# A change to a kernel

A Trainium2 kernel in raw Bass. Each change is traced through the code before it is run; then its result is given, and at the end why.

## The inputs

From the reference program:

~~~python
kernel_name = 'mk_gnn_ffn_d2_gnn_r32_6ed72a'
~~~

The reference program's inputs, by name, type and shape:

~~~text
x: float32 [3125, 256]
src: int32 [50000]
dst: int32 [50000]
edge_attr_3: float32 [50000, 3]
edge_type_64: int32 [50000]
L0_gnn_query_emb: float32 [256]
L0_gnn_Wq: float32 [256, 256]
L0_gnn_bq: float32 [256]
L0_gnn_Wk: float32 [256, 256]
L0_gnn_bk: float32 [256]
L0_gnn_Wv: float32 [256, 256]
L0_gnn_bv: float32 [256]
L0_gnn_rel_w: float32 [64, 64]
L0_gnn_Wo: float32 [256, 256]
L0_gnn_bo: float32 [256]
L0_gnn_gamma: float32 [256]
L0_gnn_beta: float32 [256]
L0_ffn_attention_mask: float32 [8, 1, 1, 128]
L0_ffn_wr: float32 [256, 1]
L0_ffn_br: float32 [1]
L0_ffn_w1: float32 [256, 1024]
L0_ffn_b1: float32 [1024]
L0_ffn_w2: float32 [1024, 256]
L0_ffn_b2: float32 [256]
L1_gnn_lin_src_w0: float32 [64, 64]
L1_gnn_lin_src_w1: float32 [64, 64]
L1_gnn_lin_dst_w0: float32 [64, 64]
L1_gnn_lin_dst_w1: float32 [64, 64]
L1_gnn_tp1_w00: float32 [64, 64]
L1_gnn_tp1_w11: float32 [64, 64]
L1_gnn_tp1_w01: float32 [64, 64]
L1_gnn_tp1_w10: float32 [64, 64]
L1_gnn_tp2_w00: float32 [64, 64]
L1_gnn_tp2_w11: float32 [64, 64]
L1_gnn_tp2_w01: float32 [64, 64]
L1_gnn_tp2_w10: float32 [64, 64]
L1_gnn_lin_hidden_w0: float32 [64, 64]
L1_gnn_lin_hidden_w1: float32 [64, 64]
L1_gnn_lin_scalar_w: float32 [64, 64]
L1_ffn_Wr: float32 [256, 8]
L1_ffn_W1s: float32 [256, 1024]
L1_ffn_b1s: float32 [1024]
L1_ffn_W2s: float32 [1024, 256]
L1_ffn_b2s: float32 [256]
L1_ffn_W1p: float32 [8, 256, 1024]
L1_ffn_b1p: float32 [8, 1024]
L1_ffn_W2p: float32 [8, 1024, 256]
L1_ffn_b2p: float32 [8, 256]
~~~

## The kernel

This version passes the check below. Parts that the changes do not touch are left out, as marked.

~~~python
from contextlib import ExitStack
import numpy as np
import concourse.bass as bass
from concourse import mybir
ALU = mybir.AluOpType
ACT = mybir.ActivationFunctionType
F32 = mybir.dt.float32
BF16 = mybir.dt.bfloat16
I32 = mybir.dt.int32
U32 = mybir.dt.uint32
AX = mybir.AxisListType
ENGINE = mybir.EngineType
# ... lines 13 to 23 left out
U = 4
T = -(-((E + NT * (EP - 1)) // EP) // (2 * U)) * 2 * U
STEPS = T // U
# ... lines 27 to 41 left out
CT = 128 // H
CS = CT // U
NC = T // CT
# ... lines 45 to 69 left out
def build_constants(nc, m):
    with ExitStack() as ctx:
# ... lines 72 to 78 left out
        def _(pool):
            ch = Chain(pool, s_made)
            ch(pool.memset(m.ones[:, :], 1.0))
            ch(pool.iota(iota_i[:, :], pattern=[[1, 128]], base=0, channel_multiplier=0))
            ch(pool.iota(part_i[:, :], pattern=[[0, 1]], base=0, channel_multiplier=1))
            ch(pool.memset(m.ident[:, :], 0.0))
            ch(pool.affine_select(out=m.ident[:, :], in_=m.ident[:, :], compare_op=ALU.not_equal, fill=1.0,
                                  base=0, pattern=[[-1, 128]], channel_multiplier=1))
            ch(pool.affine_select(out=m.before[:, :], in_=m.ones[:, :], compare_op=ALU.is_gt, fill=0.0,
                                  base=0, pattern=[[-1, 128]], channel_multiplier=1))
            ch(pool.affine_select(out=m.after[:, :], in_=m.ones[:, :], compare_op=ALU.is_gt, fill=0.0,
                                  base=0, pattern=[[1, 128]], channel_multiplier=-1))
        @block.vector
        def _(dve):
            ch = Chain(dve, s_cast)
            dve.wait_ge(s_made, 7)
            ch(dve.tensor_copy(m.iota[:, :], iota_i[:, :]))
            ch(dve.tensor_copy(m.part[:, :], part_i[:, :]))
@stage
def build_sort(nc, m, a, x_room, rows, vec, half):
# ... lines 99 to 107 left out
    with ExitStack() as ctx:
        sem = Sems(nc, ctx)
        def sb(name, shape, dt=F32):
            return ctx.enter_context(nc.sbuf_tensor(f"o_{name}", shape, dt))
        def ps(name, parts=128):
            return ctx.enter_context(nc.psum_tensor(f"o_{name}", [parts, 512], F32))
# ... lines 114 to 140 left out
        earlier = [sb(f"earlier{b}", [EP, U]) for b in range(2)]
# ... lines 142 to 210 left out
        def _(sp):
# ... lines 212 to 231 left out
            sp.dma_start(w_vk[:, :, 0:D], half(a["L0_gnn_Wv"])).then_inc(s_w, 16)
            sp.dma_start(w_vk[:, :, D:2 * D], half(a["L0_gnn_Wk"])).then_inc(s_w, 16)
            sp.dma_start(w_q[:, :, :], half(a["L0_gnn_Wq"])).then_inc(s_w, 16)
# ... lines 235 to 330 left out
        def _(pe):
            def turn_rows(to, x):
                for b in range(NB):
                    last = pe.transpose(to[0:BT, b * EP:(b + 1) * EP], x[:, b * BT:(b + 1) * BT], m.ident[:, :])
# ... lines 335 to 371 left out
            pe.transpose(ps_q[0:P, 128:128 + NH], hist_t[:, :], m.ident[0:NH, 0:NH]).then_inc(s_sum, 1)
            pe.wait_ge(s_pre, HIST)
            pe.matmul(ps_q[0:P, 192:192 + NH], m.ones[0:P, 0:P], hist[:, :], start=True, stop=True)
            pe.matmul(ps_q[0:P, 256:256 + NH], m.after[0:P, 0:P], hist[:, :], start=True, stop=True
                      ).then_inc(s_sum, 1)
            pe.wait_ge(s_turned, 2)
            for s in range(-1, ST):
# ... lines 379 to 390 left out
                if j is not None:
# ... lines 392 to 394 left out
                    for k in range(2):
                        last = pe.transpose(ps_t[:, k * 128:k * 128 + P], m.h[:, j, k * 128:(k + 1) * 128],
                                            m.ident[0:P, 0:P])
# ... lines 398 to 411 left out
        def _(dve):
# ... lines 413 to 433 left out
            def hot(s, b):
                dve.tensor_tensor(lo_hot[b][:, :, :], m.iota[:, None, 0:P].to_broadcast([EP, U, P]),
                                  lo[:, U * s:U * s + U, None].to_broadcast([EP, U, P]), ALU.is_equal
                                  ).then_inc(s_hot, 1)
            for s in range(ST):
                if s % PART == 0:
                    ts = slice(U * s, U * (s + PART))
                    dve.tensor_tensor(hi_hot[:, ts, :], m.iota[:, None, 0:NH].to_broadcast([EP, U * PART, NH]),
# ... lines 442 to 457 left out
            ch(dve.tensor_tensor_scan(tile_end[:, :], m.ones[0:P, 0:NH], tiles_f[:, :], 0.0, ALU.mult, ALU.add))
# ... lines 459 to 462 left out
            def prepare(s):
# ... lines 464 to 472 left out
                for u in range(U):
                    last = dve.scalar_tensor_tensor(junk[:, u, :], row[r][:, u * EP:(u + 1) * EP],
                                                    dst_f[:, U * s + u:U * s + u + 1], m.before[:, :],
                                                    ALU.is_equal, ALU.mult, accum_out=earlier[b][:, u:u + 1])
                last.then_inc(s_rank, 1)
            def add_counts(s):
# ... lines 479 to 483 left out
                before = run[1 - b][:, U - 1, :] if s else start[:, :]
                dve.tensor_tensor(run[b][:, :, :], ps_cnt[0:P, 0:U * NH].rearrange("p (u n) -> p u n", n=NH),
                                  before[:, None, :].to_broadcast([P, U, NH]), ALU.add).then_inc(s_run, 1)
# ... lines 487 to 498 left out
            def number_tiles():
# ... lines 500 to 502 left out
                ch(dve.tensor_tensor(number[:, :], number[:, :], m.iota[0:STEPS, 0:U], ALU.add))
# ... lines 504 to 577 left out
def build_reload(nc, m, a):
# ... lines 579 to 586 left out
    with ExitStack() as ctx:
        sem = Sems(nc, ctx)
        def sb(name, shape, dt=F32):
            return ctx.enter_context(nc.sbuf_tensor(f"r_{name}", shape, dt))
# ... lines 591 to 600 left out
        ps_k = ctx.enter_context(nc.psum_tensor("r_psk", [128, 2 * D], F32))
# ... lines 602 to 631 left out
        def _(pe):
            i64 = m.ident[0:64, 0:64]
# ... lines 634 to 658 left out
            for half in range(2):
                to, rows = ps_k[:, half * D:(half + 1) * D], half * 128
                for k in range(3):
                    at = PADS - k
                    pe.matmul(to, pick[:, at + rows:at + rows + 128], fill[:, at:at + D], start=k == 0, stop=False)
                last = pe.matmul(to, pick_x[:, rows:rows + 128], fill_x[:, :], start=False, stop=True)
            last.then_inc(s_tr, 1)
        @block.vector
        def _(dve):
# ... lines 668 to 670 left out
            ch(dve.tensor_copy(pick[:, 64 + PADS:64 + PADS + 190:3], m.ident[0:64, 0:64]))
            ch(dve.tensor_copy(pick_x[:, 0:64], m.ident[0:64, 0:64]))
# ... lines 673 to 701 left out
def build_links(nc, m):
    W = NC * 128
    with ExitStack() as ctx:
        sem = Sems(nc, ctx)
        def sb(name, shape, dt=F32):
            return ctx.enter_context(nc.sbuf_tensor(f"k_{name}", shape, dt))
        dst4 = sb("dst4", [EP, T, H])
        dt = sb("dt", [128, NC, 128])
        ends = sb("ends", [128, NC, 2, H])
# ... lines 711 to 716 left out
        ps_r = ctx.enter_context(nc.psum_tensor("k_psr", [STEPS, 2 * U * EP], F32))
        ps_e = ctx.enter_context(nc.psum_tensor("k_pse", [H, 1024], F32))
        AT_LO, AT_HS = 2 * T, 2 * T + NC
        s_ch = sem("k_ch")
# ... lines 721 to 726 left out
        def _(dve):
            ch = Chain(dve, s_ch)
            ch(dve.tensor_copy(dst4[:, :, :], m.rec[:, 0:T, R_DST:R_DST + 1].to_broadcast([EP, T, H])))
            marks["dst4"] = ch.n
            ch(dve.tensor_reduce(m.hsel[:, :], m.ident.rearrange("p (t h) -> p h t", h=H), AX.X, ALU.add))
            ch(dve.tensor_reduce(m.tsel[:, :], m.ident.rearrange("p (t h) -> p t h", h=H), AX.X, ALU.add))
            ch(dve.tensor_copy(last[:, :], m.ident[:, 127:128].to_broadcast([EP, H])))
# ... lines 734 to 736 left out
            ch(dve.tensor_tensor(ends[:, :, :, :], dt[:, :, 0::127, None].to_broadcast([128, NC, 2, H]),
                                 m.hsel[:, None, None, :].to_broadcast([128, NC, 2, H]), ALU.mult))
            marks["ends"] = ch.n
            row = dt.rearrange("p c e -> p (c e)")
            ch(dve.tensor_tensor(m.cut[:, 1:W], row[:, 1:W], row[:, 0:W - 1], ALU.not_equal))
            ch(dve.memset(m.cut[:, 0:W + 1:128], 0.0))
            marks["cut"] = ch.n
            dve.wait_ge(s_pe, 3)
            ch(dve.tensor_copy(flat[:, 0:AT_HS + 128], ps_e[:, 0:AT_HS + 128]))
            first, end = flat[:, 0:T], flat[:, T:2 * T]
            ch(dve.tensor_copy(m.hsel_t[:, :], flat[:, AT_HS:AT_HS + 128]))
            ch(dve.memset(joined[:, :], 0.0))
            ch(dve.tensor_tensor(joined[:, 1:T], first[:, 1:T], end[:, 0:T - 1], ALU.is_equal))
            ch(dve.tensor_tensor(single[:, :], first, end, ALU.is_equal))
            for side in range(2):
                nxt = joined[:, side:side + T]
                ch(dve.tensor_tensor(m.link[:, side, :], single[:, :], nxt, ALU.mult))
                ch(dve.tensor_scalar(m.link[:, side, :], m.link[:, side, :], 1.0, BIG, ALU.subtract, ALU.mult))
                ch(dve.tensor_scalar(m.link[:, 2 + side, :], nxt, 1.0, BIG, ALU.subtract, ALU.mult))
            ch(dve.memset(m.cross[:, :, :], 0.0))
            ch(dve.tensor_copy(m.cross[:, 0, 1:NC], flat[:, AT_LO:AT_LO + NC - 1]))
            ch(dve.tensor_copy(m.cross[:, 1, 1:NC], joined[:, CT:T:CT]))
        @block.tensor
        def _(pe):
            for k, field in enumerate((R_LO, R_TYPE)):
                for u in range(U):
                    last_ = pe.transpose(ps_r[:, (k * U + u) * EP:(k * U + u + 1) * EP], m.rec[:, u:T:U, field],
                                         m.ident[:, :])
            last_.then_inc(s_pe, 1)
            pe.wait_ge(s_ch, marks["dst4"])
            for c in range(NC):
                last_ = pe.transpose(ps_d[:, c * 128:(c + 1) * 128],
                                     dst4[:, c * CT:(c + 1) * CT, :].rearrange("p t h -> p (t h)"), m.ident[:, :])
            last_.then_inc(s_pe, 1)
            pe.wait_ge(s_ch, marks["ends"])
            for side in range(2):
                for c in range(NC):
                    pe.matmul(ps_e[:, side * T + c * CT:side * T + (c + 1) * CT], ends[:, c, side, :], m.tsel[:, :],
                              start=True, stop=True)
            pe.matmul(ps_e[:, AT_LO:AT_LO + NC], last[:, :], m.rec[:, CT - 1:T:CT, R_LO], start=True, stop=True)
            pe.transpose(ps_e[:, AT_HS:AT_HS + 128], m.hsel[:, :], m.ident[:, :]).then_inc(s_pe, 1)
        @block.scalar
        def _(act):
            act.wait_ge(s_pe, 1)
            act.activation(turned[:, :], ps_r[:, :], ACT.Copy).then_inc(s_act, 1)
            act.wait_ge(s_ch, marks["cut"])
            act.activation(m.cut[:, :], m.cut[:, :], ACT.Copy, scale=-BIG).then_inc(s_act, 1)
        @block.sync
        def _(sp):
            sp.wait_ge(s_act, 1)
            sp.dma_start(m.rows_d[:, :], turned[:, :]).then_inc(s_out, 16)
            sp.wait_ge(s_out, 16)
@stage
def build_attention(nc, m, room):
    W = U * EP
    HW = HD + 1
    R = 3
    with ExitStack() as ctx:
        sem = Sems(nc, ctx)
        used = [0]
        def sb(name, shape, dt=F32):
            return ctx.enter_context(nc.sbuf_tensor(f"a_{name}", shape, dt))
        def part(n):
            used[0] += n
            return room[:, used[0] - n:used[0]]
        strip = sb("strip", [EP, LANE_STEPS * U, PLACES + 1, D])
        rowb = [sb(f"row{r}", [128, 2 * W], BF16) for r in range(R)]
        ht = [sb(f"ht{b}", [128, 2 * W], BF16) for b in range(2)]
        kmod = part(U * D).rearrange("p (u d) -> p u d", u=U)
        hot = [part(U * P).rearrange("p (u n) -> p u n", u=U) for _ in range(2)]
        msg = [part(U * H * HW).rearrange("p (u h d) -> p u h d", u=U, h=H) for _ in range(2)]
        both = part(256)
        bwd, fwd = both[:, 0:128], both[:, 128:256]
        turned, top = part(128), part(128)
        ends = part(2 * H).rearrange("p (c h) -> p c h", c=2)
        mine = part(2 * CT).rearrange("p (c t) -> p c t", c=2)
        cc = part(2)
        fac = part(H)[0:P, :]
        sc = [part(CT * H).rearrange("p (t h) -> p t h", h=H) for _ in range(3)]
        reach = part(CT + 1)[0:H, :]
        over = part(P)[0:H, :]
        back = part(CT + 1)[0:H, :]
        carry = part(2 * CT)[0:H, :].rearrange("h (c t) -> h c t", c=2)
        drop = part(1)[0:H, :]
# ... lines 821 to 826 stand in the diff
        ps_i, ps_f, ps_m = ps_c[:, 192:192 + 2 * CT], ps_c[0:P, 256:256 + H], ps_c[:, 384:512]
        s_row = [sem(f"a_row{r}") for r in range(R)]
        s_kv = [sem(f"a_kv{r}") for r in range(R)]
        s_go = sem("a_go")
        s_ht = sem("a_ht")
        s_q = sem("a_q")
        s_rel = sem("a_rel")
        s_kmod = sem("a_kmod")
        s_prod = sem("a_prod")
        s_sum = sem("a_sum")
        s_hot = sem("a_hot")
        s_wv = sem("a_wv")
        s_mm = sem("a_mm")
        s_add = sem("a_add")
        s_scaled = sem("a_scaled")
        s_link = sem("a_link")
        s_ch = sem("a_ch")
        s_w = sem("a_w")
        s_fac = sem("a_fac")
        s_kept = [sem(f"a_kept{b}") for b in range(2)]
        block = ctx.enter_context(nc.Block())
        LINKS, CHAIN = 5, 18
        KEEP = LAG + R
        (XS, FWD, BWD, ENDS, FIRST, REACH, BACK, LEFT, RIGHT, MINE, DROP, OVER, DIAG, CC, FWD_L, BWD_R, TOP, LESS
         ) = range(1, CHAIN + 1)
        def added(s, u):
            return 1 + s * U + u
        def lanes(s):
            return slice(s % LANE_STEPS * U, s % LANE_STEPS * U + U), s // LANE_STEPS % PLACES
        def node_tiles(s, engine):
            return node_tiles_of(nc, m, s, engine)
        @block.gpsimd
        def _(pool):
            for s in range(STEPS):
                if s >= LANE_STEPS:
                    pool.wait_ge(s_kmod, s - LANE_STEPS + 1)
                    pool.sem_inc(s_go, 1)
                behind = s - LANE_STEPS * (PLACES - 1)
                if behind >= 0:
                    pool.wait_ge(s_wv, behind + 1)
                    pool.sem_inc(s_go, 1)
                lane, place = lanes(s)
                for u in range(U):
                    t = s * U + u
                    pool.indirect_dma_start(
                        out=strip[:, lane.start + u, place:place + 2, :].rearrange("p a d -> p (a d)"), out_offset=None,
                        in_=m.kv_d[:, :], in_offset=bass.IndirectOffsetOnAxis(ap=m.src[:, t:t + 1], axis=0)
                        ).then_inc(s_kv[s % R], 16)
        @block.sync
        def _(sp):
            for s in range(STEPS + KEEP):
                if s < STEPS:
                    if s >= R:
                        sp.wait_ge(s_ht, s - R + 1)
                    sp.dma_start(rowb[s % R][:, :], m.rows_d[s:s + 1, :].to_broadcast([128, 2 * W])
                                 ).then_inc(s_row[s % R], 16)
                v = s - KEEP
                if v >= 0:
                    sp.wait_ge(s_hot, v + 1)
                    sp.dma_start(m.hot_d[v], hot[v % 2]).then_inc(s_kept[v % 2], 16)
            for b in range(2):
                sp.wait_ge(s_kept[b], 16 * len(range(b, STEPS, 2)))
        @block.scalar
        def _(act):
            def weighted(s):
                c, k, b = s // CS, s % CS, s % 2
                lane, place = lanes(s)
                w = sc[c % 3]
                if s >= 2:
                    act.wait_ge(s_mm, U * (s - 1))
                act.wait_ge(s_w, c + 1)
                for u in range(U):
                    for h in range(H):
                        act.activation(msg[b][:, u, h, 0:HD], strip[:, lane.start + u, place, h * HD:(h + 1) * HD],
                                       ACT.Copy, scale=w[:, k * U + u, h:h + 1])
                act.activation(msg[b][:, :, :, HD], w[:, k * U:k * U + U, :], ACT.Copy).then_inc(s_wv, 1)
            for now in range(STEPS + LAG):
                c = now // CS - 1
                if now % CS == 1 and 0 <= c < NC:
                    act.wait_ge(s_link, LINKS * c + 4)
                    act.activation(fac[:, :], ps_f[:, :], ACT.Exp).then_inc(s_fac, 1)
                if now >= LAG:
                    weighted(now - LAG)
                if now % CS == 1 and 0 <= c < NC:
                    act.wait_ge(s_ch, CHAIN * c + LESS)
                    act.activation(sc[c % 3][:, :, :], sc[c % 3][:, :, :], ACT.Exp).then_inc(s_w, 1)
        @block.tensor
        def _(pe):
            def queries(s):
                b = s % 2
                pe.wait_ge(s_ht, s + 1)
                tiles = node_tiles(s, ENGINE.PE)
                if s >= 2:
                    pe.wait_ge(s_prod, s - 1)
                for u, j in enumerate(tiles):
                    for k in range(3):
                        last = pe.matmul(ps_q[b][:, u, :], ht[b][0:P, u * EP:(u + 1) * EP], m.q[:, j, k, :],
                                         start=k == 0, stop=k == 2)
                last.then_inc(s_q, 1)
            def relations(s):
                if s >= 1:
                    pe.wait_ge(s_kmod, s)
                for u in range(U):
                    for k in range(3):
# ... lines 931 to 936 stand in the diff
                    pe.wait_ge(s_hot, s + 1)
                    pe.wait_ge(s_wv, s + 1)
                for u in (2 * half, 2 * half + 1):
                    pe.wait_ge(s_add, added(s, u) - 1)
                    pe.matmul(ps_v[u % 2][:, 0:H * HW], hot[b][:, u, :],
                              msg[b][:, u, :, :].rearrange("p h d -> p (h d)"), start=True, stop=True
                              ).then_inc(s_mm, 1)
            def turn_scores(c):
                pe.wait_ge(s_sum, CS * (c + 1))
                pe.transpose(ps_x, sc[c % 3].rearrange("p t h -> p (t h)"), m.ident[:, :]).then_inc(s_link, 1)
            def gather_ends(c):
                pe.wait_ge(s_ch, CHAIN * c + ENDS)
                for side in range(2):
                    last = pe.matmul(ps_e[:, side * CT:(side + 1) * CT], ends[:, side, :], m.tsel[:, :],
                                     start=True, stop=True)
                last.then_inc(s_link, 1)
            def spread_carry(c):
                pe.wait_ge(s_ch, CHAIN * c + RIGHT)
                pe.matmul(ps_i, m.hsel_t[:, :], carry.rearrange("h c t -> h (c t)"), start=True, stop=True
                          ).then_inc(s_link, 1)
            def spread_drop(c):
                pe.wait_ge(s_ch, CHAIN * c + DIAG)
                pe.matmul(ps_f, over[:, :], diag[:, :], start=True, stop=True).then_inc(s_link, 1)
            def turn_top(c):
                pe.wait_ge(s_ch, CHAIN * c + TOP)
                pe.wait_ge(s_fac, c + 1)
                pe.transpose(ps_m, top, m.ident[:, :]).then_inc(s_link, 1)
            queries(0)
            relations(0)
            for now in range(STEPS + LAG + 1):
                c, k, v = now // CS - 1, now % CS, now - LAG - 1
                if k == 0 and 0 <= c < NC:
# ... lines 969 to 986 stand in the diff
        def _(dve):
            def make(s):
                dve.wait_ge(s_row[s % R], 16 * (s // R) + 16)
                if s >= 2:
                    dve.wait_ge(s_rel, s - 1)
                dve.tensor_scalar(ht[s % 2][:, :], rowb[s % R][:, :], m.part[:, 0:1], None, ALU.is_equal
                                  ).then_inc(s_ht, 1)
            def modify(s):
                lane, place = lanes(s)
                dve.wait_ge(s_kv[s % R], 16 * U * (s // R) + 16 * U)
                dve.wait_ge(s_rel, s + 1)
                if s:
                    dve.wait_ge(s_sum, s)
                dve.tensor_tensor(kmod.rearrange("p u (h d) -> p u h d", h=H),
                                  strip[:, lane, place + 1, :].rearrange("p u (h d) -> p u h d", h=H),
                                  ps_r[:, 0:U, None, :].to_broadcast([EP, U, H, HD]), ALU.add).then_inc(s_kmod, 1)
            def multiply(s):
                dve.wait_ge(s_q, s + 1)
                dve.wait_ge(s_kmod, s + 1)
                dve.tensor_tensor(kmod[:, :, :], kmod[:, :, :], ps_q[s % 2][:, :, :], ALU.mult).then_inc(s_prod, 1)
            def total(s):
                dve.wait_ge(s_prod, s + 1)
                k = s % CS
                dve.tensor_reduce(sc[s // CS % 3][:, k * U:k * U + U, :].rearrange("p u h -> p (u h)"),
                                  kmod.rearrange("p u (h d) -> p (u h) d", h=H), AX.X, ALU.add).then_inc(s_sum, 1)
            def one_hot(s):
                if s >= 2:
                    dve.wait_ge(s_mm, U * (s - 1))
                    dve.wait_ge(s_kept[s % 2], 16 * (s // 2))
                dve.tensor_tensor(hot[s % 2][:, :, :], m.iota[:, None, 0:P].to_broadcast([EP, U, P]),
                                  m.rec[:, s * U:s * U + U, R_LO:R_LO + 1].to_broadcast([EP, U, P]), ALU.is_equal
                                  ).then_inc(s_hot, 1)
            def add(s, u, tiles):
                if s < 0:
                    return
                dve.wait_ge(s_mm, s * U + u + 1)
                dve.wait_ge(s_add, added(s, u))
                if u == 0 and s >= CS and s % CS == 0:
                    dve.wait_ge(s_scaled, s // CS)
                agg = m.agg[:, tiles[u], :, :].rearrange("p h d -> p (h d)")
                dve.tensor_tensor(agg, agg, ps_v[u % 2][:, 0:H * HW], ALU.add).then_inc(s_add, 1)
            def rescale(c):
                j = nc.values_load_multi_w_load_instructions(
                    m.node_tile[0:1, c * CT - 1:c * CT], engines=[ENGINE.DVE], min_val=0, max_val=NT - 1,
                    skip_runtime_bounds_check_because="the sort writes the least of the group's number and NT - 1")[1][0]
                dve.wait_ge(s_fac, c + 1)
                dve.wait_ge(s_add, added(c * CS, 0))
                dve.tensor_tensor(m.agg[:, j, :, :], m.agg[:, j, :, :], fac[:, :, None].to_broadcast([P, H, HW]),
                                  ALU.mult).then_inc(s_scaled, 1)
            def chain(c, n):
                return s_ch, CHAIN * c + n
            def scans(c, left, right):
                at = c * 128
                dve.tensor_tensor_scan(fwd, m.cut[:, at:at + 128], turned, left, ALU.add, ALU.max).then_inc(s_ch, 1)
                dve.tensor_tensor_scan(bwd[:, ::-1], m.cut[:, at + 1:at + 129][:, ::-1], turned[:, ::-1], right,
                                       ALU.add, ALU.max).then_inc(s_ch, 1)
            def in_tile(c):
                dve.wait_ge(s_link, LINKS * c + 1)
                dve.tensor_copy(turned, ps_x).then_inc(s_ch, 1)
                dve.wait_ge(*chain(c, XS))
                scans(c, -BIG, -BIG)
                dve.wait_ge(*chain(c, BWD))
                dve.tensor_tensor(ends[:, :, :], both[:, 0::255, None].to_broadcast([128, 2, H]),
                                  m.hsel[:, None, :].to_broadcast([128, 2, H]), ALU.mult).then_inc(s_ch, 1)
            def across(c):
                at = c * CT
                dve.tensor_copy(reach[:, 0:1], reach[:, CT:CT + 1]).then_inc(s_ch, 1)
                dve.wait_ge(s_link, LINKS * c + 2)
                dve.wait_ge(*chain(c, FIRST))
                dve.tensor_tensor_scan(reach[:, 1:CT + 1], m.link[:, 0, at:at + CT], ps_e[:, CT:2 * CT],
                                       reach[:, 0:1], ALU.add, ALU.max).then_inc(s_ch, 1)
                dve.tensor_tensor_scan(back[:, 0:CT][:, ::-1], m.link[:, 1, at:at + CT][:, ::-1],
                                       ps_e[:, 0:CT][:, ::-1], -BIG, ALU.add, ALU.max).then_inc(s_ch, 1)
                dve.wait_ge(*chain(c, REACH))
                dve.tensor_tensor(carry[:, 0, :], reach[:, 0:CT], m.link[:, 2, at:at + CT], ALU.add
                                  ).then_inc(s_ch, 1)
                dve.wait_ge(*chain(c, BACK))
                dve.tensor_tensor(carry[:, 1, :], back[:, 1:CT + 1], m.link[:, 3, at:at + CT], ALU.add
                                  ).then_inc(s_ch, 1)
            def pick(c):
                dve.wait_ge(s_link, LINKS * c + 3)
                dve.tensor_tensor(mine[:, :, :], ps_i.rearrange("p (c t) -> p c t", c=2),
                                  m.tsel[:, None, :].to_broadcast([128, 2, CT]), ALU.mult).then_inc(s_ch, 1)
                dve.tensor_scalar(drop[:, :], carry[:, 0, 0:1], back[:, 0:1], 0.0, ALU.subtract, ALU.min
                                  ).then_inc(s_ch, 1)
                dve.tensor_scalar(over[:, :], m.iota[0:H, 0:P], m.cross[:, 0, c:c + 1], m.cross[:, 1, c:c + 1],
                                  ALU.is_equal, ALU.mult).then_inc(s_ch, 1)
                dve.wait_ge(*chain(c, DROP))
                dve.tensor_scalar(diag[:, :], m.ident[0:H, 0:H], drop[:, 0:1], None, ALU.mult).then_inc(s_ch, 1)
                dve.wait_ge(*chain(c, MINE))
                dve.tensor_reduce(cc, mine[:, :, :], AX.X, ALU.add).then_inc(s_ch, 1)
            def raise_top(c):
# ... lines 1079 to 1081 left out
                dve.tensor_tensor(top, fwd, bwd, ALU.max).then_inc(s_ch, 1)
            def lessen(c):
                dve.wait_ge(s_link, LINKS * c + 5)
                flat = sc[c % 3].rearrange("p t h -> p (t h)")
                dve.tensor_tensor(flat, flat, ps_m, ALU.subtract).then_inc(s_ch, 1)
# ... lines 1087 to 1093 left out
            for now in range(STEPS + LAG + 2):
                c, k, v = now // CS - 1, now % CS, now - LAG - 1
                linked = 0 <= c < NC
# ... lines 1097 to 1127 left out
def build_geometric(nc, m):
# ... lines 1129 to 1134 left out
    with ExitStack() as ctx:
        sem = Sems(nc, ctx)
        def sb(name, shape, dt=F32):
            return ctx.enter_context(nc.sbuf_tensor(name, shape, dt))
# ... lines 1139 to 1243 left out
        def _(pe):
            def turn(s, r):
                pe.wait_ge(s_y, s + 1)
                for u in range(U):
                    last = pe.transpose(ps_t[:, u, :], rows[r][:, u, 0:128], m.ident[:, :])
# ... lines 1249 to 1266 left out
            def aggregate(s, k):
                if k == 0:
                    pe.wait_ge(s_msg, s + 1)
                    pe.wait_ge(s_xm, s + 1)
                pe.wait_ge(s_sum, s * U + 2 * k + 2)
                for u in (2 * k, 2 * k + 1):
                    last = pe.matmul(ps_a[k][:, u % 2, :], hot[s % RH][:, u, :], msg[s % RM][:, u, :], start=True, stop=True)
                last.then_inc(s_prod, 1)
# ... lines 1275 to 1277 left out
            for s in range(STEPS + BEHIND):
# ... lines 1279 to 1281 left out
                if s >= BEHIND:
                    aggregate(s - BEHIND, 0)
                if s + 1 < STEPS:
                    hidden(s + 1, 1 - b)
                if s >= BEHIND:
                    aggregate(s - BEHIND, 1)
# ... lines 1288 to 1360 left out
def build_dense(nc, m, a, rows, vec, half):
# ... lines 1362 to 1366 left out
    with ExitStack() as ctx:
        sem = Sems(nc, ctx)
        def sb(name, shape, dt=F32):
            return ctx.enter_context(nc.sbuf_tensor(f"d_{name}", shape, dt))
        bank = [ctx.enter_context(nc.psum_tensor(f"d_ps{b}", [128, 512], F32)) for b in range(8)]
# ... lines 1372 to 1433 left out
        s_ch = sem("d_ch")
# ... lines 1435 to 1525 left out
        def _(pe):
            def turn_sums(g, i):
# ... lines 1528 to 1531 left out
                for n, j in enumerate(tiles(g, i)):
                    for k in range(2):
                        to = (2 * n + k) * 128
                        last = pe.transpose(ps_t[q % 2][:, to:to + P], slot[g % 2][:, j - g * G, k * 128:(k + 1) * 128],
                                            m.ident[0:P, 0:P])
# ... lines 1537 to 1547 left out
            def turn(g, i):
# ... lines 1549 to 1552 left out
                for n, j in enumerate(tiles(g, i)):
                    for k in range(2):
                        at = (2 * n + k) * 128
                        last = pe.transpose(ps_w[q % 2][:, at:at + P], m.h[:, j, k * 128:(k + 1) * 128],
                                            m.ident[0:P, 0:P])
# ... lines 1558 to 1622 left out
            def turn_back(g, i):
# ... lines 1624 to 1627 left out
                for n, j in enumerate(tiles(g, i)):
                    for k in range(2):
                        at = (2 * n + k) * 128
                        last = pe.transpose(bank[q % 2][:, at:at + P], m.h[:, j, k * 128:(k + 1) * 128], m.ident[0:P, 0:P])
# ... lines 1632 to 1654 left out
        def _(act):
# ... lines 1656 to 1680 left out
            def root(g):
                act.wait_ge(s_ch, STEPS_LN * g + 5)
# ... lines 1683 to 1707 left out
            act.dma_start(wo[:, :, :], half(a["L0_gnn_Wo"])).then_inc(s_c, 16)
# ... lines 1709 to 1768 left out
        def _(dve):
# ... lines 1770 to 1848 left out
            def moments(g):
# ... lines 1850 to 1854 left out
                ch = Chain(dve, s_ch)
# ... lines 1856 to 1863 left out
            def normalise(g):
# ... lines 1865 to 1867 left out
                dve.wait_ge(s_ch, STEPS_LN * g + STEPS_LN)
# ... lines 1869 to 1875 left out
            def own_weights(g):
# ... lines 1877 to 1880 left out
                dve.tensor_tensor(own[:, :, :], row[:, g * G * P:(g + 1) * G * P].rearrange("p (u n) -> p u n", u=G),
                                  m.ident[0:P, None, 0:P].to_broadcast([P, G, P]), ALU.mult).then_inc(s_own, 1)
                dve.wait_ge(s_own, g + 1)
                dve.tensor_reduce(w[:, js], own[:, :, :], AX.X, ALU.add).then_inc(s_w, 1)
            def order(j):
# ... lines 1886 to 1896 left out
                dve.scalar_tensor_tensor(junk[:, 3, 0:P], row[:, lo:hi], mine, m.before[0:P, 0:P],
# ... lines 1898 to 2000 left out
def build_tail(nc, m, a, out, rows):
# ... lines 2002 to 2005 left out
    with ExitStack() as ctx:
        sem = Sems(nc, ctx)
        def sb(name, shape, dt=F32):
            return ctx.enter_context(nc.sbuf_tensor(f"e_{name}", shape, dt))
        def ps(name, banks):
            return ctx.enter_context(nc.psum_tensor(f"e_{name}", [128, 512 * banks], F32))
# ... lines 2012 to 2070 left out
        s_ch = sem("e_ch")
# ... lines 2072 to 2107 left out
        def _(dve):
            def normalise(n):
# ... lines 2110 to 2118 left out
                ch = Chain(dve, s_ch)
# ... lines 2120 to 2133 left out
            def empty_list():
                ch = Chain(dve, s_none)
                ch(dve.tensor_reduce(odd[:, :], m.ident[:, 1:128:2], AX.X, ALU.add))
                ch(dve.tensor_scalar(odd[:, :], odd[:, :], float(ETX), float(N), ALU.mult, ALU.add))
                ch(dve.memset(listed[:, :, :], 0.0))
                ch(dve.tensor_scalar(listed[:, :, 1].bitcast(U32), m.iota[:, 0:ETX], odd[:, 0:1], None, ALU.add))
# ... lines 2140 to 2146 left out
            def weigh():
# ... lines 2148 to 2152 left out
                ch(dve.tensor_scalar(number[:, :], m.iota[0:P, 0:NT], float(P), m.part[0:P, 0:1], ALU.mult, ALU.add))
# ... lines 2154 to 2174 left out
            def place_rows():
                dve.wait_ge(s_cnt, 1)
                ch(dve.tensor_copy(tot.rearrange("p j e -> p (j e)"), ps_l[0:P, 0:NT * NE]))
                for e in range(NE):
                    dve.tensor_tensor_scan(upto[:, :, e], m.ones[0:P, 0:NT], tot[:, :, e], 0.0, ALU.mult, ALU.add
# ... lines 2180 to 2186 left out
                ch(dve.tensor_tensor_scan(end[:, :], m.ones[0:P, 0:NE], cnt[:, :], 0.0, ALU.mult, ALU.add))
# ... lines 2188 to 2201 left out
                ch(dve.tensor_tensor(passed, m.iota[0:1, 0:ETX, None].to_broadcast([1, ETX, NE]),
# ... lines 2203 to 2248 left out
        def _(sp):
# ... lines 2250 to 2263 left out
            for i in range(2):
                sp.dma_start(m.x_d[N:N + EP, i * 128:(i + 1) * 128], m.ones[:, :]).then_inc(s_base, 16)
# ... lines 2266 to 2337 left out
        def _(pe):
            def turn(g, i):
# ... lines 2340 to 2343 left out
                for n, j in enumerate(tiles(g, i)):
                    for k in range(2):
                        to = (2 * n + k) * 128
                        last = pe.transpose(banks[q % 3][:, to:to + P], m.h[:, j, k * 128:(k + 1) * 128],
                                            m.ident[0:P, 0:P])
# ... lines 2349 to 2386 left out
            def count_rows():
                flat = sel.rearrange("p j e -> p (j e)")
                pe.wait_ge(s_rt, marks["sel"])
                pe.matmul(ps_l[0:P, 0:NT * NE], m.ones[0:P, 0:P], flat, start=True, stop=True)
                pe.matmul(ps_l[0:P, NT * NE:2 * NT * NE], m.after[0:P, 0:P], flat, start=True, stop=True
# ... lines 2392 to 2405 left out
            def turn_rows(t):
# ... lines 2407 to 2410 left out
                for k in range(2):
                    last = pe.transpose(ps_t[:, k * EP:(k + 1) * EP], picked[r][:, k * 128:(k + 1) * 128], m.ident[:, :])
# ... lines 2413 to 2448 left out
        def _(act):
            def root(n):
                lo, hi = SPANS[n]
                act.wait_ge(s_ch, STEPS_LN * n + 5)
# ... lines 2453 to 2478 left out
            act.wait_ge(s_rt, marks["shifted"])
            act.activation(p, mask, ACT.Exp).then_inc(s_ex, 1)
            for g in range(1, NG):
                for c in range(NF):
                    gelu_shared(g, c)
            def turned_rows(t):
                act.wait_ge(s_turn, t + 1)
                if t >= 2:
                    act.wait_ge(s_l1, 2 * t - 2)
                act.activation(xt[t % 2], ps_t[:, 0:2 * EP].rearrange("p (k e) -> p k e", k=2), ACT.Copy).then_inc(s_xt, 1)
            def gelu(t):
                e = expert(act, t)
                if t >= 2:
                    act.wait_ge(s_l2, t - 1)
                for c in range(NF):
                    if c % (NF // 2) == 0:
                        act.wait_ge(s_l1, 2 * t + c // (NF // 2) + 1)
                    last = act.activation(ht[t % 2][:, c, :], ps_h[t % 2][:, c * EP:(c + 1) * EP], ACT.Gelu,
                                          bias=b1[:, e, c:c + 1])
                last.then_inc(s_act, 1)
            act.wait_ge(s_rt, marks["router"])
            act.wait_ge(s_y, UNITS * NG)
            turned_rows(0)
            turned_rows(1)
            act.wait_ge(s_b, 16)
            for t in range(ET):
                gelu(t)
                if t + 2 < ET:
                    turned_rows(t + 2)
@stage
def move(nc, tag, loads):
    with ExitStack() as ctx:
        sem = Sems(nc, ctx)
        s = [sem(f"mv_{tag}{i}") for i in range(2)]
        block = ctx.enter_context(nc.Block())
        def issue(eng, mine, s_mine):
            for dst, src in mine:
                eng.dma_start(dst, src).then_inc(s_mine, 16)
            if mine:
                eng.wait_ge(s_mine, 16 * len(mine))
        @block.sync
        def _(sp):
            issue(sp, loads[0::2], s[0])
        @block.scalar
        def _(act):
            issue(act, loads[1::2], s[1])
def build_l0(nc, m, a, x_room, rows, vec, half):
    with ExitStack() as l1:
        def sb(name, shape, dt=F32):
            return l1.enter_context(nc.sbuf_tensor(name, shape, dt))
        m.hsel = sb("hsel", [128, H])
        m.tsel = sb("tsel", [128, CT])
        m.hsel_t = sb("hsel_t", [H, 128])
        m.link = x_room[0:H, NT * D - 2 * T:NT * D].bitcast(BF16).rearrange("h (c t) -> h c t", c=4)
        m.cross = sb("cross", [H, 2, NC])
        m.cut = sb("cut", [128, NC * 128 + 1], BF16)
        m.rel_b = sb("rel_b", [NREL, 3, HD], BF16)
        m.q = sb("q", [P, NT, 3, D], BF16)
        build_sort(nc, m, a, x_room, rows, vec, half)
        build_reload(nc, m, a)
        build_links(nc, m)
        build_attention(nc, m, x_room)
class Memory:
    pass
def build(nc, a, out):
    m = Memory()
    with ExitStack() as top:
        def sb(name, shape, dt=F32, to=top):
            return to.enter_context(nc.sbuf_tensor(name, shape, dt))
        def dram(name, shape, dt=F32):
            return nc.dram_tensor(name, shape, dt, kind="Internal").ap()
        m.rec_d = dram("rec_d", [TX * EP, REC])
        m.dst_rows_d = dram("dst_rows_d", [ER_T, EP])
        m.lo_rows_d = dram("lo_rows_d", [ER_T, EP], BF16)
        m.nt_d = dram("nt_d", [T], I32)
        m.kv_d = dram("kv_d", [N, 2 * D])
        m.rows_d = dram("rows_d", [STEPS, 2 * U * EP], BF16)
        m.hot_d = dram("hot_d", [STEPS, EP, U, P])
        m.wts_d = dram("wts_d", [128, 832])
        m.h_d = dram("h_d", [N, D + 256])
# ... lines 2559 to 2569 stand in the diff
        edges = top.enter_context(ExitStack())
        m.node_tile = sb("node_tile", [1, T], I32, to=edges)
        m.rec = sb("rec", [EP, TX, REC], to=edges)
        m.src = sb("src", [EP, TX], U32, to=edges)
        rows = lambda ap: ap.rearrange("(j p) d -> p j d", p=P)
        vec = lambda ap, n=P: ap.rearrange("(o d) -> o d", o=1).to_broadcast([n, ap.shape[0]])
        half = lambda ap: ap.rearrange("(k p) n -> p k n", p=128)
        build_constants(nc, m)
        agg_room = sb("agg0", [128, NT * H * (HD + 1)], to=edges)
        m.agg = agg_room[0:P, :].rearrange("p (j h d) -> p j h d", h=H, d=HD + 1)
        m.h = agg_room[0:P, 0:NT * D].rearrange("p (j d) -> p j d", d=D)
        m.mean = sb("mean", [P, NT], to=edges)
        m.rstd = sb("rstd", [P, NT], to=edges)
        build_l0(nc, m, a, x_room, rows, vec, half)
        m.unit = sb("unit", [EP, TX, 3], to=edges)
        m.unit2 = sb("unit2", [EP, TX], to=edges)
        m.w_all = sb("w_all", [128, 832], to=edges)
        m.w_h, m.w_o, m.w_s = m.w_all[:, 0:64], m.w_all[:, 64:256], m.w_all[0:64, 768:832]
        build_dense(nc, m, a, rows, vec, half)
        with ExitStack() as c0:
            m.agg = sb("agg", [P, NT, D], to=c0)
            build_geometric(nc, m)
        edges.close()
        build_tail(nc, m, a, out, rows)
_INS = ["x", "src", "dst", "edge_attr_3", "edge_type_64", "L0_gnn_query_emb", "L0_gnn_Wq", "L0_gnn_bq", "L0_gnn_Wk",
        "L0_gnn_bk", "L0_gnn_Wv", "L0_gnn_bv", "L0_gnn_rel_w", "L0_gnn_Wo", "L0_gnn_bo", "L0_gnn_gamma",
        "L0_gnn_beta", "L0_ffn_wr", "L0_ffn_br", "L0_ffn_w1", "L0_ffn_b1", "L0_ffn_w2", "L0_ffn_b2",
        "L1_gnn_lin_src_w0", "L1_gnn_lin_src_w1", "L1_gnn_tp1_w00", "L1_gnn_tp1_w11", "L1_gnn_tp1_w01",
        "L1_gnn_tp1_w10", "L1_gnn_tp2_w00", "L1_gnn_tp2_w11", "L1_gnn_tp2_w01", "L1_gnn_tp2_w10",
        "L1_gnn_lin_hidden_w0", "L1_gnn_lin_hidden_w1", "L1_gnn_lin_scalar_w", "L1_ffn_Wr", "L1_ffn_W1s",
        "L1_ffn_b1s", "L1_ffn_W2s", "L1_ffn_b2s", "L1_ffn_W1p", "L1_ffn_b1p", "L1_ffn_W2p", "L1_ffn_b2p"]
def kernel(**inputs):
    import numpy as _np
    import concourse.bacc as _bacc
    from concourse import mybir as _mybir
    from concourse.bass_utils import run_bass_kernel_spmd as _run
    nc = _bacc.Bacc("TRN2", target_bir_lowering=False, num_devices=1)
    arrays, args = {}, {}
    for name in _INS:
        x = _np.ascontiguousarray(inputs[name])
        arrays[f"in_{name}"] = x
        args[name] = nc.dram_tensor(f"in_{name}", x.shape, _mybir.dt.from_np(x.dtype), kind="ExternalInput").ap()
    out = nc.dram_tensor("out_0", (N, D), _mybir.dt.float32, kind="ExternalOutput").ap()
    build(nc, args, out)
    r = _run(nc, [arrays], core_ids=[0])
    return r.results[0]["out_0"]
~~~

## The check

Each version is built for the chip and then run in the instruction-level simulator with its race detector on. The run must end, and the outputs must be finite and agree with the reference within bounds. A version can fail by a data race, a semaphore race, a deadlock, NaN or inf, wrong values, a read of memory that it has not written, or a refusal by the build. The simulator fills memory that was never written with NaN and refuses most reads of bytes that still belong to an earlier tile. The race detector takes semaphore waits and drains, with what follows from them, as order. Queue order serves between TensorE's matmuls and transposes, except in the row-tile case below; on another engine it does not order a compute instruction's write after an earlier compute instruction's read, whatever the distance. It also counts as data races, when nothing orders them, two engines on one PSUM bank and 32-partition quadrant, reads included; two matmuls from different row tiles of one tiling mode into one bank and quadrant; and two Pool instructions in which different Q7 cores both read or both write the same 16 partitions, the cores being counted from each operand's start partition. A wait on an engine's compute instruction covers its earlier compute instructions. Most reads of SBUF or PSUM bytes last written under another tensor's name are refused, padding included.

## Change 1, to the kernel above

~~~diff
--- before.py
+++ after.py
@@ -821,6 +821,7 @@
         diag = part(H)[0:H, :]
         ps_q = [ctx.enter_context(nc.psum_tensor(f"a_psq{b}", [EP, U, D], F32)) for b in range(2)]
         ps_r = ctx.enter_context(nc.psum_tensor("a_psr", [EP, 2 * U, HD], F32))
+        idle_out = ps_r[:, U:2 * U, :].rearrange("p u d -> p (u d)")
         ps_v = [ctx.enter_context(nc.psum_tensor(f"a_psv{b}", [P, 512], F32)) for b in range(2)]
         ps_c = ctx.enter_context(nc.psum_tensor("a_psc", [128, 512], F32))
         ps_x, ps_e = ps_c[:, 0:128], ps_c[0:H, 128:128 + 2 * CT]
@@ -931,6 +932,8 @@
                         last = pe.matmul(ps_r[:, u, :], ht[s % 2][0:NREL, W + u * EP:W + (u + 1) * EP],
                                          m.rel_b[:, k, :], start=k == 0, stop=k == 2)
                 last.then_inc(s_rel, 1)
+            def keep_busy():
+                pe.matmul(idle_out, m.ident, m.shapes[:, 0:2 * 128], start=True, stop=True)
             def aggregate(s, half):
                 b = s % 2
                 if half == 0:
@@ -969,18 +972,22 @@
                     turn_scores(c)
                 if k == 1 and 0 <= c < NC:
                     spread_drop(c)
+                keep_busy()
                 if now + 1 < STEPS:
                     queries(now + 1)
                 if k == 0 and 0 <= c < NC:
                     gather_ends(c)
                 if k == 1 and 0 <= c < NC:
                     turn_top(c)
+                keep_busy()
                 if v >= 0:
                     aggregate(v, 0)
                 if k == 0 and 0 <= c < NC:
                     spread_carry(c)
+                keep_busy()
                 if now + 1 < STEPS:
                     relations(now + 1)
+                keep_busy()
                 if v >= 0:
                     aggregate(v, 1)
         @block.vector
@@ -2559,11 +2566,8 @@
         m.h2_d = dram("h2_d", [N, D])
         m.list_d = dram("list_d", [ETX * EP, 3])
         m.x_d = dram("x_d", [N + EP, D])
-        m.ident = sb("ident", [128, 128])
-        m.ones = sb("ones", [128, 128])
-        m.before = sb("before", [128, 128])
-        m.after = sb("after", [128, 128])
-        m.iota = sb("iota", [128, 128])
+        m.shapes = sb("shapes", [128, 5 * 128])
+        m.ident, m.ones, m.before, m.after, m.iota = [m.shapes[:, i * 128:(i + 1) * 128] for i in range(5)]
         m.part = sb("part", [128, 1])
         x_room = sb("x", [128, NT * D])
         m.x = x_room[0:P, :].rearrange("p (j d) -> p j d", d=D)
~~~

### Trace

1. The diff, hunk by hunk.
- `idle_out = ps_r[:, U:2 * U, :]...`: a new view of the upper half of PSUM tensor `a_psr`, `[EP, 2 * U, HD]` fp32.
- `keep_busy()`: a TensorE matmul into `idle_out`, stationary `m.ident`, moving `m.shapes[:, 0:256]`, with `start=True, stop=True`. It has no wait and no increment.
- Four `keep_busy()` calls per trip of the TensorE loop in `build_attention`: before `queries(now + 1)`, before `aggregate(v, 0)`, before `relations(now + 1)`, and before `aggregate(v, 1)`.
- The five `[128, 128]` constants become column slices of one SBUF tensor `shapes`, `[128, 640]`.

2. The constants. The old five tensors took 5 × 512 = 2560 bytes per partition; `shapes` takes 640 × 4 = 2560, so the space does not grow. `m.ident` occupies columns 0:128, `m.ones` 128:256, `m.before` 256:384, `m.after` 384:512 and `m.iota` 512:640. The slices are disjoint. Each writer in `build_constants` covers one whole slice: `pool.memset(m.ones[:, :], 1.0)`, the memset and `affine_select` of `m.ident`, the two further selects, and `dve.tensor_copy(m.iota[:, :], iota_i[:, :])`. The Pool instructions run through `Chain`, and the DVE part waits `s_made` at 7, the number of `ch(pool...)` lines printed (memset, iota, iota, memset, three selects).

3. Do users of the constants still work when these are access patterns rather than handles? The printed uses include `m.ident[:, :]`, `m.ident[0:P, 0:P]`, `m.iota[:, None, 0:P]`, `m.ident[0:P, None, 0:P]` and `m.ident.rearrange("p (t h) -> p h t", h=H)`. Each is also written elsewhere in the kernel on a slice: `room[:, ...].rearrange` for `kmod`, and `both[:, 0::255, None]`, where `both = part(256)` is itself a slice. The row step is 640 elements for all of them, with partitions still in dim 0. This closes.

4. The operands of `keep_busy`. `m.ident` is `[128, 128]`, and `m.shapes[:, 0:256]` holds the identity and the ones, both finite and written under the name `shapes` in an earlier stage. The output width is U × HD. The node feature width is D = 256, from the two 128-column slices `m.h[:, j, k * 128:(k + 1) * 128]`. PSUM has eight banks. `a_psq` takes two tensors of 4 × 256 × 4 = 4096 bytes, four banks; `a_psv` takes two banks; `a_psc` takes one. That leaves one bank of 2048 bytes for `a_psr`, so 8 × HD × 4 ≤ 2048 and HD ≤ 64. The width match with 256 moving columns needs HD = 64, hence H = 4, CT = 32, CS = 8. Then `a_psr` fills exactly one bank: bytes 0:1024 for `relations`, 1024:2048 for `idle_out`. The 256 fp32 output columns lie within one bank, and nobody reads them.

5. Does `start=True` damage an accumulation in that bank? The zero region of the first matmul is the whole bank in the written quadrants, according to the Trainium skill's PSUM page; only bits are cleared, not data. `relations(s)` issues, for each u, three matmuls with `start=k == 0, stop=k == 2`, and no `keep_busy` stands between them. When it runs afterwards, every sum is complete. TensorE matmuls finish in program order, as its tensor page states. The relation values remain intact.

6. Who else touches the `a_psr` bank? `modify(s)` on DVE waits `s_rel` at s + 1 and then reads `ps_r[:, 0:U, None, :].to_broadcast([EP, U, H, HD])`, incrementing `s_kmod`. The read covers EP partitions, 128 of them, all four quadrants. `keep_busy` writes all 128 partitions of the same bank. The columns are disjoint, but the bank and quadrants are the same.

7. Is any `keep_busy` ordered against `modify`? First trip. TensorE issues `queries(0)`, then `relations(0)`, whose last matmul raises `s_rel` to 1. At now = 0, c = -1, so `turn_scores` and `spread_drop` are skipped and the first `keep_busy` is issued with no wait. From `s_rel` = 1, DVE may start `modify(0)` as soon as `s_kv[0]` reaches 64. Nothing on TensorE since `relations(0)` has waited on `s_kmod`, and `modify(0)` waits only for an `s_rel` that the preceding `relations(0)` raised. Neither direction is ordered.

8. Further calls in the same trip. `queries(1)` waits `s_ht` at 2, and its `s >= 2` wait on `s_prod` is absent. `make(1)` raises `s_ht` to 2; it waits on `s_row` and, for s ≥ 2 only, on `s_rel`, so nothing in it depends on `modify(0)` by semaphore. The second `keep_busy` follows; v = 0 - LAG - 1 is negative, so `aggregate` is skipped, and the third comes. Only then does `relations(1)` run `pe.wait_ge(s_kmod, s)` with s = 1, which is the line that orders TensorE behind `modify(0)`. It comes after three unguarded writes. The fourth `keep_busy` follows `relations(1)` and stands in the same relation to `modify(1)`.

9. Middle and last trips. In a middle trip, `aggregate(v, 0)` waits `s_hot`, `s_wv` and `s_add` for v = now - LAG - 1, a step well behind `now`; the visible waits do not name `s_kmod` at now + 1. `turn_scores(c)` at k = 0 waits `s_sum` at 8(c + 1), with now = 8(c + 1), so it covers `modify` only up to step now - 1. The first call after it still meets `modify(now)`. In the last trips, now + 1 ≥ STEPS and no new relations are written, so the later calls eventually fall behind all the reads. The defect repeats on every trip before that.

10. How does the pair count? The PSUM page of the Trainium skill says a TensorE write and a VectorE read on one bank and quadrant collide even at disjoint columns, and asks for guarding by bank and quadrant. The check counts two engines on one bank and 32-partition quadrant as a data race. The pair of step 7 falls under both.

11. Weighing. The constant merge closes, the matmul shapes are legal, no deadlock is added because `keep_busy` has neither wait nor increment, and values survive. The remaining fault is the unordered pair of `keep_busy` and `modify` on the `a_psr` bank. It is present from the first trip of `build_attention`, and no printed wait orders it. The forecast is a data race in the form of a PSUM bank conflict.

Verdict before the run: it fails with a data race (chance of passing: 4 in 100).

### Result

The version failed with a data race.

~~~text
PsumBankConflict: PSUM bank conflict (core 0): DVE READ(a_psr) and the earlier PE WRITE(a_psr) both use PSUM bank 4, partitions 0-31, and nothing orders them: the earlier instruction is PE instruction #1463 and engine DVE is only synchronized with PE instructions through #1448.
Prior Instruction I-11286 :  PE Matmult out=[dt.float32@a_psr_set+256:[[512, 128], [1, 256]]] in=[dt.float32@shapes_set:[[640, 128], [1, 256]], dt.float32@shapes_set:[[640, 128], [1, 128]]] start_tensor_calc=True stop_tensor_calc=True tile_size=(128, 128) tile_position=(0, 0) 
Current Instruction I-23984 : DVE TensorTensor wait:S[a_rel]>=1 out=[dt.float32@x_set:[[6400, 128], [1, 1024]]] in=[dt.float32@a_strip_set+256:[[21504, 128], [1792, 4], [1, 256]], dt.float32@a_psr_set:[[512, 128], [64, 4], [0, 4], [1, 64]]] op=AluOpType.add  update:S[a_kmod]++1
~~~

## Trying a fix

Steps 7 and 8 found it: `a_psr+256` is `idle_out`, PE #1463 an unguarded `keep_busy`; DVE's `modify` knows PE only through #1448. All four calls need targets whose readers the next PE stage already awaits: `ps_q`, `ps_v`, `ps_r` only behind `s_kmod`, `ps_v`.

~~~diff
--- before.py
+++ after.py
@@ -933,6 +933,6 @@
                                          m.rel_b[:, k, :], start=k == 0, stop=k == 2)
                 last.then_inc(s_rel, 1)
-            def keep_busy():
-                pe.matmul(idle_out, m.ident, m.shapes[:, 0:2 * 128], start=True, stop=True)
+            def keep_busy(to, k, n):
+                pe.matmul(to, m.ident[0:k, 0:n], m.shapes[0:k, 0:2 * 128], start=True, stop=True)
             def aggregate(s, half):
                 b = s % 2
@@ -973,5 +973,6 @@
                 if k == 1 and 0 <= c < NC:
                     spread_drop(c)
-                keep_busy()
+                pe.wait_ge(s_prod, min(now, STEPS))
+                keep_busy(ps_q[(now + 1) % 2][:, 0, :], P, EP)
                 if now + 1 < STEPS:
                     queries(now + 1)
@@ -980,13 +981,18 @@
                 if k == 1 and 0 <= c < NC:
                     turn_top(c)
-                keep_busy()
+                if v >= 0:
+                    pe.wait_ge(s_add, added(v, 0) - 1)
+                keep_busy(ps_v[0][:, 0:2 * 128], 128, P)
                 if v >= 0:
                     aggregate(v, 0)
                 if k == 0 and 0 <= c < NC:
                     spread_carry(c)
-                keep_busy()
+                pe.wait_ge(s_kmod, min(now + 1, STEPS))
+                keep_busy(idle_out, NREL, EP)
                 if now + 1 < STEPS:
                     relations(now + 1)
-                keep_busy()
+                if v >= 0:
+                    pe.wait_ge(s_add, added(v, 2) - 1)
+                keep_busy(ps_v[0][:, 0:2 * 128], 128, P)
                 if v >= 0:
                     aggregate(v, 1)
~~~

Each call now follows the wait that the next stage makes anyway, and the stage's own matmuls restart the sums with `start=True` or use other columns. The row counts match those matmuls and both start at partition 0, in one row tile, so queue order serves. `min` caps the waits at the last count. The remaining risk is a deadlock in the closing trips, where these waits are new and the DVE loop is partly left out; the order of the earlier trips makes that unlikely. Chance of passing: 87 in 100.

The patched version passed the check.

The run confirms the four changed calls and the closing trips' waits together, no hunk alone; the patched version was not run on a chip. The patch cures the fault and keeps four fillers per trip. It gives up filling the `s_prod` and `s_kmod` waits and the first `s_add` wait of each `aggregate` half, which now precede the fillers, and the relations filler uses only `NREL` rows. Not every call follows a wait of its next stage: while `v` is negative that stage is skipped and the two `ps_v` fillers have no wait. In the printed lines they need none, since only `add` reads `ps_v`, and it first waits on `s_mm`. The forecast's view of a closing deadlock rested on left-out VectorE lines.

## Why change 1 failed

The check's rule decides: two engines on one PSUM bank and 32-partition quadrant need order, even at disjoint columns. The Trainium skill's PSUM page measured such collisions: error 1004, and colliding readers mostly get wrong data. If the accesses overlap in time, a run on a chip goes wrong too (not tried). In the passing kernel the bank's only printed writer, `relations(s)`, waits `s_kmod` at `s` for every `s` from 1 on.

The trace in hindsight. Steps 6, 7 and 10 decided it and hold. Steps 8 and 9 rest partly on left-out lines: "three unguarded writes" and "repeats on every trip" need the VectorE loop order. `queries(1)` waits `s_ht` at 2, and a wait covers that engine's earlier instructions, so calls after it would be ordered if `make(1)` followed `modify(0)`. The first call needs no such line. The failing run settles the order for the first trip. `S[a_rel]>=1` makes the read `modify(0)`, and #1448 is the last matmul of `relations(0)`. The first call follows it directly as #1449, and `queries(1)` then issues 12 matmuls. So #1463 is the third call; the fourth stands behind the `s_kmod` wait on `modify(0)`. The reported call ran after the `s_ht` wait and before `modify(0)`, so `make(1)` precedes `modify(0)`, and the three unguarded writes of step 8 hold. For later trips, step 9 still rests on left-out lines. In the patched version the first, second and fourth calls write other banks and the third waits on `s_kmod`, which removes the reported pair; its pass does not show which calls raced on later trips.

To carry over. When filler matmuls are given unused columns of a PSUM tensor, check every other engine's reads and writes of that whole bank and quadrant. Each must be ordered with the filler one way or the other: for example, the filler comes after a wait on that access, or the access comes after a wait on an increment by the filler or by a later TensorE matmul or transpose.
